# A change to a kernel

A Trainium2 kernel in Tile for eight cores. Each change is traced through the code before it is run; then its result is given, and at the end why.

## The inputs

From the reference program:

~~~python
kernel_name = 'mk_adj_preln_d4_adj_r2_abf3d5'
~~~

The reference program's inputs, by name, type and shape, before any split over the cores:

~~~text
x: bfloat16 [3327, 256]
adj: bfloat16 [3327, 3327]
L1_gnn_W_sa: bfloat16 [256, 256]
L1_gnn_a_sa: bfloat16 [1, 512]
L1_gnn_W_gcnb: bfloat16 [256, 256]
L1_gnn_b_gcnb: bfloat16 [256]
L1_gnn_Wa: bfloat16 [1, 512]
L1_gnn_ba: bfloat16 [1]
L1_gnn_Wb: bfloat16 [1, 512]
L1_gnn_bb: bfloat16 [1]
L2_gnn_Wq: bfloat16 [256, 256]
L2_gnn_bq: bfloat16 [256]
L2_gnn_Wk: bfloat16 [256, 256]
L2_gnn_bk: bfloat16 [256]
L2_gnn_Wv: bfloat16 [256, 256]
L2_gnn_bv: bfloat16 [256]
L3_gnn_W_stack: bfloat16 [2, 256, 512]
~~~

## The kernel

This version passes the check below. Lines that stand in the diff are not repeated here, as marked.

~~~python
from contextlib import contextmanager
import concourse.bass as bass
from concourse import mybir
F32 = mybir.dt.float32
BF = mybir.dt.bfloat16
ACT = mybir.ActivationFunctionType
ALU = mybir.AluOpType
AX = mybir.AxisListType
N = 3327
D = 256
OWN = 416
# ... lines 12 to 17 stand in the diff
class K:
    def __init__(self, tc, ins, out):
        self.tc, self.nc, self.ins, self.out = tc, tc.nc, ins, out
    def jts(self, c):
# ... lines 22 to 27 stand in the diff
        nc, sb, ins = self.nc, self.const, self.ins
        iota_r = sb.tile([128, 128], F32, name="iota_r")
        iota_c = sb.tile([128, 1], F32, name="iota_c")
        nc.gpsimd.iota(iota_r[:], [[1, 128]], base=0, channel_multiplier=0, allow_small_or_imprecise_dtypes=True)
        nc.gpsimd.iota(iota_c[:], [[0, 1]], base=0, channel_multiplier=1, allow_small_or_imprecise_dtypes=True)
        self.ident = sb.tile([128, 128], BF, name="ident")
# ... lines 34 to 39 stand in the diff
    def load_rows(self):
        nc, ins = self.nc, self.ins
        eng = nc.sync
        pid = eng.partition_id()
        r0 = eng.snap(pid * OWN)
        last = eng.snap((pid * 2911 + 2911) // 7)
        self.x16, self.adjr = [], []
        for t in range(4):
            x = self.const.tile([128, D], BF, name=f"x16_{t}")
            self.x16.append(x)
        for t in range(4):
            n = TW[t] if t < 3 else 31
            eng.dma_start(out=self.x16[t][:n, :], in_=ins["x"][bass.ds(r0 + t * 128, n), :])
        eng.dma_start(out=self.x16[3][31:32, :], in_=ins["x"][bass.ds(last, 1), :])
# ... lines 54 to 60 stand in the diff
            self.adjr.append(a)
    def load_weights(self):
        nc, sb, ins = self.nc, self.const, self.ins
        q = nc.scalar
        def nat(name, ap, pool=None):
            w = (pool or sb).tile([128, 2, ap.shape[1]], BF, name=name)
            q.dma_start(out=w[:], in_=ap.rearrange("(k p) e -> p k e", p=128))
            return w
        def rowb(name, ap1):
            n = ap1.shape[0]
            t = sb.tile([128, n], BF, name=name)
            q.dma_start(out=t[:], in_=ap1.rearrange("(o n) -> o n", o=1).partition_broadcast(128) if False else ap1.unsqueeze(0).broadcast_to([128, n]))
            return t
        def col(name, ap1):
            t = sb.tile([128, 2], BF, name=name)
            q.dma_start(out=t[:], in_=ap1.rearrange("(k p) -> p k", p=128))
            return t
        self.Wsa = nat("Wsa", ins["L1_gnn_W_sa"][:, :])
        self.Wg = sb.tile([128, 2, 258], BF, name="Wg")
        q.dma_start(out=self.Wg[:, :, :256], in_=ins["L1_gnn_W_gcnb"][:, :].rearrange("(k p) e -> p k e", p=128))
        wa, wb = ins["L1_gnn_Wa"][0, :], ins["L1_gnn_Wb"][0, :]
        self.au = col("au", ins["L1_gnn_a_sa"][0, 0:256])
        self.av = col("av", ins["L1_gnn_a_sa"][0, 256:512])
        ca1, cb1 = col("ca1", wa[0:256]), col("cb1", wb[0:256])
        self.ca2, self.cb2 = col("ca2", wa[256:512]), col("cb2", wb[256:512])
        self.bab = sb.tile([128, 2], BF, name="bab")
        q.dma_start(out=self.bab[:, 0:1], in_=ins["L1_gnn_ba"][:].unsqueeze(0).broadcast_to([128, 1]))
        q.dma_start(out=self.bab[:, 1:2], in_=ins["L1_gnn_bb"][:].unsqueeze(0).broadcast_to([128, 1]))
        self.bg = rowb("bg", ins["L1_gnn_b_gcnb"][:])
        self.bv = rowb("bv", ins["L2_gnn_bv"][:])
        self.bqc = col("bqc", ins["L2_gnn_bq"][:])
        Wq = nat("P", ins["L2_gnn_Wq"][:, :], self.Pp)
        self.Wk = nat("Wk", ins["L2_gnn_Wk"][:, :])
        Wv = nat("P", ins["L2_gnn_Wv"][:, :], self.Pp)
        self.W1, W2 = [], []
        for l in range(2):
            w = nat(f"W3_{l}", ins["L3_gnn_W_stack"][l, :, :])
            self.W1.append(w)
            W2.append(w)
        nc.gpsimd.tensor_copy(self.Wg[:, :, 256], ca1[:])
        nc.gpsimd.tensor_copy(self.Wg[:, :, 257], cb1[:])
        self.bqf = sb.tile([128, 2], F32, name="bqf")
# ... lines 103 to 109 stand in the diff
                    nc.tensor.transpose(pv[:, ke, kd * 128:(kd + 1) * 128],
                                        src[:, kd, off + ke * 128:off + ke * 128 + 128], self.ident[:])
            nc.vector.tensor_copy(o[:], pv)
            return o
        WsaT = tr("WsaT", self.Wsa, 0)
        self.WqT = tr("WqT", Wq, 0)
        self.WvT = tr("WvT", Wv, 0)
        self.W2T = [tr(f"W2T_{l}", W2[l], 256) for l in range(2)]
        ps = self.ms()
        av = sb.tile([128, 2, 2], BF, name="avlr")
        nc.gpsimd.tensor_copy(av[:, :, 0], self.au[:])
        nc.gpsimd.tensor_copy(av[:, :, 1], self.av[:])
        for kd in range(2):
            for ke in range(2):
                nc.tensor.matmul(ps[:, kd * 2:kd * 2 + 2], WsaT[:, ke, kd * 128:(kd + 1) * 128], av[:, ke, :],
                                 start=ke == 0, stop=ke == 1)
        wf = sb.tile([128, 2, 2], F32, name="wf")
        nc.vector.tensor_copy(wf[:], ps[:, 0:4].rearrange("p (k c) -> p k c", k=2))
        self.wv = sb.tile([128, 2, 6], BF, name="wv")
        lo = sb.tile([128, 2, 2], F32, name="wlo")
        for c, s in ((0, 1), (2, 0)):
            nc.vector.tensor_copy(self.wv[:, :, c], wf[:, :, s])
            nc.vector.tensor_tensor(lo[:, :, s], wf[:, :, s], self.wv[:, :, c], ALU.subtract)
            nc.vector.tensor_copy(self.wv[:, :, c + 1], lo[:, :, s])
        nc.vector.tensor_copy(self.wv[:, :, 4], self.ca2[:])
        nc.vector.tensor_copy(self.wv[:, :, 5], self.cb2[:])
        self.wlr = sb.tile([128, 2, 2, 128], BF, name="wlr")
        for k in range(2):
            for c in range(2):
                nc.vector.tensor_copy(self.wlr[:, k, c, :], self.wv[:, k, 2 + c:3 + c].broadcast_to([128, 128]))
    def ln(self, x, out, n):
        nc, w = self.nc, self.work
        st = w.tile([128, 6], F32, name="lnst")
        mv = w.tile([128, 2], F32, name="lnmv")
        nc.vector.bn_stats(st[:n], x)
        nc.vector.bn_aggr(mv[:n], st[:n])
        ve = w.tile([128, 1], F32, name="lnve")
# ... lines 147 to 155 stand in the diff
        hTg = [self.gat.tile([128, 8, 2 * TW[c]], BF, name=f"hTg_{c}") for c in range(4)] if with_T else []
        outs = [g[:] for g in hg + hTg]
        with self.tc.collective(replica_groups=[list(range(8))], shared_outs=outs, sems=len(outs)) as cc:
            self.cc, self.nhg, self.nhTg = cc, hg, hTg
            yield
        self.hg, self.hTg = hg, hTg
    def send(self, t, h, hT=None):
        cc = self.cc
        if hT is not None:
            inc = cc.remote_dma_broadcast_einops(self.nhTg[t][:], hT, remote_sem=cc.sems[4 + t], repeat="R d f -> S d R f")
            cc.wait_inc(cc.sems[4 + t], inc, acquire=[self.nhTg[t][:]])
        pat = dict(repeat="R p f -> S p R f") if t < 3 else dict(repeat="R (q p) f -> S (R p) q f", sizes={"p": 16})
        inc = cc.remote_dma_broadcast_einops(self.nhg[t][:], h, remote_sem=cc.sems[t], **pat)
        cc.wait_inc(cc.sems[t], inc, acquire=[self.nhg[t][:]])
    def transpose_own(self, src, n, name):
        nc = self.nc
        ps = self.msb()
        o = self.keep.tile([128, 2, n], BF, name=name, bufs=2 if name.startswith("hT") else 1)
        pv = ps[:, :2 * n].rearrange("p (k i) -> p k i", k=2)
        for k in range(2):
            nc.tensor.transpose(pv[:, k, :], src[:n, k * 128:(k + 1) * 128], self.ident[:n, :n])
        nc.vector.tensor_copy(o[:], pv)
        return o
    def jslice(self, jt):
        c = jt // 8
        return self.hg[c][:, jt - c * 8, :]
    def layer0(self):
        nc, w, tc = self.nc, self.work, self.tc
        with self.exchange(HW, False):
            for t in range(4):
                n = TW[t]
                h = w.tile([128, HW], BF, name=f"h0_{t}", bufs=1)
                nc.vector.memset(h[:, 256:260], 1.0)
                self.ln(self.x16[t][:n, :], h[:n, :256], n)
                self.send(t, h[:n, :])
        self.adjT = self.const.tile([128, NJ, OWN], BF, name="adjT")
        self.maskT = self.big.tile([128, NJ, OWN], BF, name="maskT")
        self.tailc = []
        self.x1 = []
        for t in range(4):
            n = TW[t]
            tcol = self.const.tile([128, 2, 8, 16], BF, name=f"tailc_{t}")
            self.tailc.append(tcol)
            av = self.adjr[t][:n, :].rearrange("i (r x) -> i r x", r=8)
            nc.gpsimd.tensor_copy(tcol[:n], av[:, :, 384:416].rearrange("i r (q p) -> i q r p", q=2))
            for c in range(4):
                jts = self.jts(c)
                ps = self.psT.tile([128, 8, 128], BF, name="pt")
                for ji, jt in enumerate(jts):
                    src = av[:, ji, c * 128:(c + 1) * 128] if c < 3 else tcol[:n, ji, :, :].rearrange("i r p -> i (r p)")
                    nc.tensor.transpose(ps[:, ji, :n], src, self.ident[:n, :n])
                dst = self.adjT[:, jts[0]:jts[-1] + 1, t * 128:t * 128 + n]
                if c % 2 == 0:
                    nc.scalar.copy(dst, ps[:, :len(jts), :n])
# ... lines 210 to 236 stand in the diff
            nc.vector.scalar_tensor_tensor(x1[:n], tm[:n, :256], rd[:n, 0:1], self.x16[t][:n, :], ALU.mult, ALU.add)
            self.x1.append(x1)
            self.publish1(t)
    def publish1(self, t):
        nc, w = self.nc, self.work
        n = TW[t]
        if t == 0:
            self.SLb = self.big.tile([128, OWN], F32, name="SLb")
            self.sm = []
        h = w.tile([128, HW], BF, name=f"h1_{t}", bufs=1)
        nc.vector.memset(h[:, 256:258], 1.0)
        self.ln(self.x1[t][:n], h[:n, :256], n)
        hT = self.transpose_own(h, n, f"hT_{t}")
        ps = self.ms()
        for k in range(2):
            nc.tensor.matmul(ps[:n, 0:6], hT[:, k, :], self.wv[:, k, :], start=k == 0, stop=k == 1)
        s = self.keep.tile([128, 6], F32, name=f"sm_{t}")
        nc.vector.tensor_copy(s[:n], ps[:n, 0:6])
        nc.vector.tensor_tensor(s[:n, 0:1], s[:n, 0:1], s[:n, 1:2], ALU.add)
        nc.vector.tensor_copy(h[:n, 258:259], s[:n, 0:1])
        nc.vector.tensor_tensor(h[:n, 259:260], s[:n, 0:1], h[:n, 258:259], ALU.subtract)
        self.send(t, h[:n, :])
        self.sm.append(s)
        ps = self.ms()
        i = 0
        for k in range(2):
            for c in range(2):
                nc.tensor.matmul(ps[:, :n], self.wlr[:, k, c, :], hT[:, k, :], start=i == 0, stop=i == 3)
                i += 1
        nc.scalar.copy(self.SLb[:, t * 128:t * 128 + n], ps[:, :n])
    def layer1(self):
        nc, w = self.nc, self.work
        SLb, sm = self.SLb, self.sm
        eT = self.maskT
        for c in range(4):
            jts = self.jts(c)
            nj = len(jts)
            sr = w.tile([128, 8], F32, name="sr")
            nc.vector.tensor_tensor(sr[:, :nj], self.hg[c][:, :, 258], self.hg[c][:, :, 259], ALU.add)
# ... lines 276 to 304 stand in the diff
            z2 = w.tile([128, 2], F32, name="z2")
            nc.vector.tensor_tensor(z2[:n], pb[:n, 256:258], sm[t][:n, 4:6], ALU.add)
            nc.vector.tensor_tensor(z2[:n], z2[:n], self.bab[:n], ALU.add)
            a = self.keep.tile([128, 2], F32, name=f"att_{t}")
            nc.scalar.activation(z2[:n], z2[:n], ACT.Tanh, scale=0.5)
            nc.vector.tensor_scalar(a[:n], z2[:n], 0.5, 0.5, ALU.mult, ALU.add)
            g = self.keep.tile([128, 256], F32, name=f"gb_{t}")
            nc.vector.tensor_tensor(g[:n], pb[:n, :256], self.bg[:n], ALU.add)
            nc.vector.tensor_scalar(g[:n], g[:n], a[:n, 1:2], None, ALU.mult)
            at.append(a)
            gb.append(g)
            x1h = self.x1[t]
            nc.gpsimd.tensor_scalar(x1h[:n], x1h[:n], 1.0, 0.5, ALU.mult, ALU.add)
        self.x2 = []
        self.at, self.gb = at, gb
        with self.exchange(D, True):
            self.layer1_rows()
    def layer1_rows(self):
        nc, w = self.nc, self.work
# ... lines 324 to 333 stand in the diff
            nc.scalar.activation(sl[:n], sl[:n], ACT.Exp)
            rden = w.tile([128, 1], F32, name="rden")
            nc.vector.scalar_tensor_tensor(rden[:n], sl[:n], 1e-5, pe[:n, 256:257], ALU.mult, ALU.add)
            nc.vector.reciprocal(rden[:n], rden[:n])
            nc.vector.tensor_tensor(rden[:n], rden[:n], at[t][:n, 0:1], ALU.mult)
            xi = w.tile([128, 256], BF, name="xi")
            nc.scalar.activation(xi[:n], pe[:n, :256], ACT.Copy, scale=rden[:n, 0:1])
            xiT = self.transpose_own(xi, n, f"tsT_{t}")
# ... lines 342 to 348 stand in the diff
            nc.vector.scalar_tensor_tensor(x2[:n], pre[:n], 0.5, self.x1[t][:n], ALU.mult, ALU.add)
            self.x2.append(x2)
            self.publish_att(t, x2, "a", self.WqT, self.Wk, self.bqf, 1.0 / 16.0)
            nc.gpsimd.tensor_tensor(x2[:n], x2[:n], self.bv[:n], ALU.add)
    def publish_att(self, t, x, tag, Wa, Wb, bias, scale):
        n = TW[t]
        if t == 0:
            self.h, self.qp = [], []
        if tag is not None:
            h = self.keep.tile([128, D], BF, name=f"h{tag}_{t}")
            self.ln(x[:n], h[:n, :], n)
        else:
            h = x
        hT = self.transpose_own(h, n, f"hT_{t}")
        self.send(t, h[:n, :], hT[:].rearrange("p k i -> p (k i)"))
        self.h.append(h)
        self.qp.append(self.q_two(t, hT, Wa, Wb, bias, scale))
# ... lines 366 to 429 stand in the diff
            self.nc.tensor.matmul(py[:n, :256], OT[:, k, :n], W[:, k, 0:256], start=k == 0, stop=k == 1)
        return py
    def q_two(self, t, hT, Wa, Wb, bias, scale):
        nc, w = self.nc, self.work
        n = TW[t]
        p1 = self.ms()
        q = w.tile([128, 2, 128], BF, name="q1")
        for e in range(2):
            for k in range(2):
                nc.tensor.matmul(p1[:, e * 128:e * 128 + n], Wa[:, k, e * 128:(e + 1) * 128], hT[:, k, :],
                                 start=k == 0, stop=k == 1)
        for e in range(2):
            if bias is None:
                nc.scalar.copy(q[:, e, :n], p1[:, e * 128:e * 128 + n])
            else:
                nc.scalar.activation(q[:, e, :n], p1[:, e * 128:e * 128 + n], ACT.Identity, bias=bias[:, e:e + 1])
        p2 = self.ms()
        qp = self.keep.tile([128, 2, n], BF, name=f"qp_{t}", bufs=2)
        for e in range(2):
            for k in range(2):
                nc.tensor.matmul(p2[:, e * 128:e * 128 + n], Wb[:, k, e * 128:(e + 1) * 128], q[:, k, :n],
                                 start=k == 0, stop=k == 1)
        nc.vector.tensor_scalar(qp[:], p2[:, :256].rearrange("p (k i) -> p k i", k=2)[:, :, :n], scale, None, ALU.mult)
        return qp
    def layer2(self):
        nc, w = self.nc, self.work
        self.x3 = []
        def finish(t, OT, rinv):
            n = TW[t]
            py = self.proj(OT, n, self.WvT)
            x3 = self.keep.tile([128, D], F32, name=f"xa_{t}")
            nc.vector.scalar_tensor_tensor(x3[:n], py[:n, :256], rinv[:n, 0:1], self.x2[t][:n], ALU.mult, ALU.add)
            self.x3.append(x3)
            self.publish_att(t, x3, "b", self.W1[0], self.W2T[0], None, 1.0)
        with self.exchange(D, True):
            self.attention("add", finish)
    def layer3(self):
        nc, w = self.nc, self.work
        hb = self.h
# ... lines 469 to 475 stand in the diff
            self.publish_att(t, o, None, self.W1[1], self.W2T[1], None, 1.0)
        with self.exchange(D, True):
            self.attention("mul", finish_a)
        hx = self.h
        gl = [self.gat.tile([128, 8, D], BF, name=f"hg_{t}") if t < 3 else self.gat.tile([128, 8, D], BF, name="hTg_0") for t in range(4)]
# ... lines 481 to 487 stand in the diff
            nc.vector.tensor_tensor(o[:n], y[:n], self.x3[t][:n], ALU.add)
            cc = self.cc
            inc = cc.remote_dma_broadcast_einops(gl[t][:n], o[:n, :], remote_sem=cc.sems[t], repeat="R p f -> S p R f")
            cc.wait_inc(cc.sems[t], inc, acquire=[gl[t][:n]])
            out = self.out
            eng = nc.sync
            m = n if t < 3 else 31
            eng.dma_start(out=out[0:7 * OWN, :].rearrange("(r x) d -> x r d", r=7)[t * 128:t * 128 + n], in_=gl[t][:n, 0:7, :])
            eng.dma_start(out=out[7 * OWN + t * 128:7 * OWN + t * 128 + m, :], in_=gl[t][:m, 7, :])
        with self.tc.collective(replica_groups=[list(range(8))], shared_outs=[g[:] for g in gl], sems=4) as self.cc:
            self.attention("mul", finish_b)
    def run(self):
        tc = self.tc
# ... lines 501 to 508 stand in the diff
            self.layer0()
            self.layer1()
            self.layer2()
            self.layer3()
def kernel(tc, ins, outs):
    K(tc, ins, outs[0]).run()
~~~

## The check

Each version is built for the chip and then run in the instruction-level simulator with its race detector on. The run must end, and the outputs must be finite and agree with the reference within bounds. A version can fail by a data race, a semaphore race, a deadlock, NaN or inf, wrong values, a read of memory that it has not written, or a refusal by the build. The simulator fills memory that was never written with NaN and refuses most reads of bytes that still belong to an earlier tile. Tile gives a tile its slot at its first write; tiles of one tag take their slots in the order in which the code first writes them, while other ready work may be reordered; a deadlock over slots is found when the kernel is built.

## Change 1, to the kernel above

~~~diff
--- before.py
+++ after.py
@@ -12,6 +12,8 @@
 TW = [128, 128, 128, 32]
 NJ = 26
 EPS = 1e-5
+GT = [[0, 1, 2, 3, 4, 5, 6], [8, 9, 10, 11, 12, 13, 14], [16, 17, 18, 19, 20, 21, 22], [7, 15, 23, 24, 25]]
+SC = [(i * 512, 512) for i in range(6)] + [(3072, 255)]
 HW = 260
 def input_shard_spec():
     return {}
@@ -22,6 +24,8 @@
         return range(c * 8, c * 8 + 8) if c < 3 else range(24, 26)
     def ms(self):
         return self.psM.tile([128, 512], F32, name="m")
+    def ss(self):
+        return self.psS.tile([128, 512], F32, name="s")
     def msb(self):
         return self.psM.tile([128, 1024], BF, name="m")
     def setup(self):
@@ -34,6 +38,14 @@
         nc.vector.tensor_scalar(self.ident[:], iota_r[:], iota_c[:, 0:1], None, ALU.is_equal)
         self.ident2 = sb.tile([128, 128], BF, name="ident2")
         nc.vector.tensor_scalar(self.ident2[:], iota_r[:], iota_c[:, 0:1], 2.0, ALU.is_equal, ALU.mult)
+        self.identF = sb.tile([128, 128], F32, name="identF")
+        nc.vector.tensor_scalar(self.identF[:], iota_r[:], iota_c[:, 0:1], None, ALU.is_equal)
+        self.G = sb.tile([128, 32], F32, name="G")
+        nc.vector.tensor_reduce(self.G[:], self.identF[:].rearrange("p (g i) -> p i g", g=4), AX.X, ALU.add)
+        self.Gb = sb.tile([128, 32], BF, name="Gb")
+        nc.vector.tensor_copy(self.Gb[:], self.G[:])
+        self.one = sb.tile([1, 1], F32, name="one")
+        nc.vector.memset(self.one[:], 1.0)
         self.pw = sb.tile([128, 2], F32, name="pw")
         nc.vector.memset(self.pw[:, 0:1], -0.5)
         nc.vector.memset(self.pw[:, 1:2], 0.5)
@@ -54,7 +66,10 @@
         for t in range(4):
             n = TW[t] if t < 3 else 31
             a = self.const.tile([128, N + 1], BF, name=f"adjr_{t}")
-            nc.vector.memset(a[:TW[t], N:N + 1], 0.0)
+            if t < 3:
+                nc.vector.memset(a[:, N:N + 1], 0.0)
+            else:
+                nc.gpsimd.memset(a[:], 0.0)
             eng.dma_start(out=a[:n, :N], in_=ins["adj"][bass.ds(r0 + t * 128, n), :])
             if t == 3:
                 eng.dma_start(out=a[31:32, :N], in_=ins["adj"][bass.ds(last, 1), :])
@@ -103,7 +118,7 @@
         nc.gpsimd.tensor_copy(self.bqf[:], self.bqc[:])
         def tr(name, src, off):
             ps = self.msb()
-            o = sb.tile([128, 2, 256], BF, name=name)
+            o = self.work.tile([128, 2, 256], BF, name="PT", bufs=2) if name == "WsaT" else sb.tile([128, 2, 256], BF, name=name)
             pv = ps[:, :512].rearrange("p (e d) -> p e d", e=2)
             for ke in range(2):
                 for kd in range(2):
@@ -147,9 +162,9 @@
         nc.vector.tensor_scalar(ve[:n], mv[:n, 1:2], EPS, None, ALU.add)
         rs = w.tile([128, 1], F32, name="lnrs")
         nc.gpsimd.tensor_tensor(rs[:n], ve[:n], self.pw[:n, 0:1], ALU.pow)
-        nm = w.tile([128, 1], F32, name="lnnm")
-        nc.vector.tensor_scalar(nm[:n], mv[:n, 0:1], rs[:n, 0:1], -1.0, ALU.mult, ALU.mult)
-        nc.scalar.activation(out, x, ACT.Relu, bias=nm[:n, 0:1], scale=rs[:n, 0:1])
+        xm = w.tile([128, D], F32, name="tm")
+        nc.vector.tensor_scalar(xm[:n], x, mv[:n, 0:1], 0.0, ALU.subtract, ALU.max)
+        nc.vector.tensor_scalar(out, xm[:n], rs[:n, 0:1], None, ALU.mult)
     @contextmanager
     def exchange(self, width, with_T):
         hg = [self.gat.tile([128, len(self.jts(c)), width], BF, name=f"hg_{c}") for c in range(4)]
@@ -197,7 +212,7 @@
             tcol = self.const.tile([128, 2, 8, 16], BF, name=f"tailc_{t}")
             self.tailc.append(tcol)
             av = self.adjr[t][:n, :].rearrange("i (r x) -> i r x", r=8)
-            nc.gpsimd.tensor_copy(tcol[:n], av[:, :, 384:416].rearrange("i r (q p) -> i q r p", q=2))
+            nc.gpsimd.tensor_copy(tcol[:], self.adjr[t][:].rearrange("i (r x) -> i r x", r=8)[:, :, 384:416].rearrange("i r (q p) -> i q r p", q=2))
             for c in range(4):
                 jts = self.jts(c)
                 ps = self.psT.tile([128, 8, 128], BF, name="pt")
@@ -210,27 +225,56 @@
                 else:
                     nc.vector.tensor_copy(dst, ps[:, :len(jts), :n])
                 nc.vector.tensor_scalar(self.maskT[:, jts[0]:jts[-1] + 1, t * 128:t * 128 + n], dst, 0.0, None, ALU.is_gt)
+        self.adjTt = self.const.tile([128, 7, 4, 32], BF, name="adjTt")
+        nc.gpsimd.memset(self.adjTt[:], 0.0)
+        for g in range(4):
+            for u, jt in enumerate(GT[g]):
+                nc.gpsimd.tensor_copy(self.adjTt[:, u, g, :], self.adjT[:, jt, 384:416])
         with self.exchange(HW, False):
             self.layer0_rows()
+    def fold(self, dst_ps, parts, cols):
+        for p, o in zip(parts, dst_ps):
+            self.nc.tensor.matmul(o[:32, :cols], self.G[:], p[:, :cols], start=True, stop=True)
+    def tail_mm(self, m, width):
+        nc = self.nc
+        ps = self.ss()
+        for jt in range(NJ):
+            g = jt % 4
+            nc.tensor.matmul(ps[32 * g:32 * g + 32, :width], m[:, jt, 384:416], self.jslice(jt)[:, :width],
+                             start=jt < 4, stop=jt >= NJ - 4, skip_group_check=True)
+        return ps
     def layer0_rows(self):
         nc, w = self.nc, self.work
         for t in range(4):
             n = TW[t]
-            ps = self.psS.tile([128, 1024], F32, name="s")
-            for jt in range(NJ):
-                for o, m in ((0, self.adjT), (512, self.maskT)):
-                    nc.tensor.matmul(ps[:n, o:o + 257], m[:, jt, t * 128:t * 128 + n], self.jslice(jt)[:, :257],
-                                     start=jt == 0, stop=jt == NJ - 1)
+            if t < 3:
+                psa, psm = self.ss(), self.ss()
+                for jt in range(NJ):
+                    for o, m in ((psa, self.adjT), (psm, self.maskT)):
+                        nc.tensor.matmul(o[:n, :257], m[:, jt, t * 128:t * 128 + n], self.jslice(jt)[:, :257],
+                                         start=jt == 0, stop=jt == NJ - 1)
+            else:
+                parts = []
+                for i, m in enumerate((self.maskT, self.adjT)):
+                    pp = self.tail_mm(m, 257)
+                    sp = w.tile([128, 257], F32, name=("part0", "Pt")[i], bufs=1)
+                    if i:
+                        nc.vector.tensor_copy(sp[:], pp[:, :257])
+                    else:
+                        nc.scalar.copy(sp[:], pp[:, :257])
+                    parts.append(sp)
+                psm, psa = self.ms(), self.ms()
+                self.fold((psm, psa), parts, 257)
             nrm = w.tile([128, 1], F32, name="nrm")
             cnt = w.tile([128, 1], F32, name="cnt")
-            nc.vector.tensor_copy(cnt[:n], ps[:n, 768:769])
+            nc.vector.tensor_copy(cnt[:n], psm[:n, 256:257])
             nc.gpsimd.tensor_tensor(nrm[:n], cnt[:n], self.pw[:n, 1:2], ALU.pow)
             nc.vector.tensor_scalar(nrm[:n], nrm[:n], 1e-12, None, ALU.max)
             rn = w.tile([128, 1], F32, name="rn")
             nc.vector.reciprocal(rn[:n], nrm[:n])
             tm = w.tile([128, 257], F32, name="tm")
-            nc.scalar.activation(tm[:n], ps[:n, 512:769], ACT.Copy, scale=rn[:n, 0:1])
-            nc.vector.tensor_tensor(tm[:n], tm[:n], ps[:n, 0:257], ALU.add)
+            nc.scalar.activation(tm[:n], psm[:n, 0:257], ACT.Copy, scale=rn[:n, 0:1])
+            nc.vector.tensor_tensor(tm[:n], tm[:n], psa[:n, 0:257], ALU.add)
             rd = w.tile([128, 1], F32, name="rd")
             nc.vector.reciprocal(rd[:n], tm[:n, 256:257])
             x1 = self.keep.tile([128, D], F32, name=f"xa_{t}")
@@ -276,29 +320,38 @@
             srm = w.tile([128, 8], F32, name="srm")
             nc.gpsimd.tensor_scalar(srm[:, :nj], sr[:, :nj], -0.01, 0.0, ALU.mult, ALU.add)
             for ji, jt in enumerate(jts):
-                z = w.tile([128, OWN], F32, name="z", bufs=2)
+                z = w.tile([128, OWN], F32, name="PT", bufs=2)
                 nc.vector.tensor_scalar(z[:], SLb[:], sr[:, ji:ji + 1], 0.0, ALU.add, ALU.max)
                 e = w.tile([128, OWN], BF, name="e", bufs=2)
                 nc.scalar.activation(e[:], z[:], ACT.Exp, scale=-0.99, bias=srm[:, ji:ji + 1])
                 nc.vector.tensor_tensor(eT[:, jt, :], e[:], self.maskT[:, jt, :], ALU.mult)
-        ps = self.psS.tile([128, 1024], F32, name="s")
+        pa, pb = self.ss(), self.ss()
+        acc = [pa[:, 0:256], pa[:, 256:512], pb[:, 0:256]]
         for c in range(4):
-            for t in range(4):
-                n = TW[t]
+            for t in range(3):
                 for jt in self.jts(c):
-                    nc.tensor.matmul(ps[:n, t * 256:t * 256 + 256], self.adjT[:, jt, t * 128:t * 128 + n],
-                                     self.jslice(jt)[:, :256], start=(jt == 0 and t % 2 == 0), stop=jt == NJ - 1,
-                                     skip_group_check=True)
+                    nc.tensor.matmul(acc[t], self.adjT[:, jt, t * 128:t * 128 + 128], self.jslice(jt)[:, :256],
+                                     start=(jt == 0 and t != 1), stop=jt == NJ - 1, skip_group_check=True)
         tsb = []
-        for t in range(4):
-            n = TW[t]
+        for t in range(3):
             o = self.keep.tile([128, 256], BF, name=f"tsb_{t}")
-            nc.scalar.copy(o[:n], ps[:n, t * 256:t * 256 + 256])
+            nc.scalar.copy(o[:], acc[t])
             tsb.append(o)
+        pp = self.tail_mm(self.adjT, 256)
+        o = self.keep.tile([128, 256], BF, name="tsb_3")
+        nc.scalar.copy(o[:], pp[:, :256])
+        tsb.append(o)
         at, gb = [], []
         for t in range(4):
             n = TW[t]
-            tsT = self.transpose_own(tsb[t], n, f"tsT_{t}")
+            if t < 3:
+                tsT = self.transpose_own(tsb[t], n, f"tsT_{t}")
+            else:
+                pp = self.ms()
+                tsT = self.keep.tile([128, 2, 32], BF, name="tsT_3")
+                for k in range(2):
+                    nc.tensor.matmul(pp[:, k * 32:k * 32 + 32], tsb[3][:, k * 128:(k + 1) * 128], self.Gb[:], start=True, stop=True)
+                nc.vector.tensor_copy(tsT[:], pp[:, :64].rearrange("p (k i) -> p k i", k=2))
             pb = self.ms()
             for k in range(2):
                 nc.tensor.matmul(pb[:n, :258], tsT[:, k, :], self.Wg[:, k, :], start=k == 0, stop=k == 1)
@@ -324,10 +377,17 @@
         sm, at, gb, eT = self.sm, self.at, self.gb, self.maskT
         for t in range(4):
             n = TW[t]
-            pe = self.psS.tile([128, 1024], F32, name="s")
-            for jt in range(NJ):
-                nc.tensor.matmul(pe[:n, :257], eT[:, jt, t * 128:t * 128 + n], self.jslice(jt)[:, :257],
-                                 start=jt == 0, stop=jt == NJ - 1)
+            if t < 3:
+                pe = self.ss()
+                for jt in range(NJ):
+                    nc.tensor.matmul(pe[:n, :257], eT[:, jt, t * 128:t * 128 + n], self.jslice(jt)[:, :257],
+                                     start=jt == 0, stop=jt == NJ - 1)
+            else:
+                pp = self.tail_mm(eT, 257)
+                sp = w.tile([128, 257], F32, name="part0", bufs=1)
+                nc.vector.tensor_copy(sp[:], pp[:, :257])
+                pe = self.ms()
+                self.fold((pe,), (sp,), 257)
             sl = w.tile([128, 1], F32, name="sl")
             nc.vector.tensor_tensor(sl[:n], sm[t][:n, 2:3], sm[t][:n, 3:4], ALU.add)
             nc.vector.tensor_scalar(sl[:n], sl[:n], 0.01, 80.0, ALU.mult, ALU.min)
@@ -342,7 +402,7 @@
             px = self.ms()
             for k in range(2):
                 nc.tensor.matmul(px[:n, :256], xiT[:, k, :], self.Wsa[:, k, :], start=k == 0, stop=k == 1)
-            pre = w.tile([128, 256], F32, name="pre")
+            pre = w.tile([128, 256], F32, name="tm")
             nc.vector.tensor_tensor(pre[:n], px[:n, :256], gb[t][:n], ALU.add)
             nc.scalar.activation(pre[:n], pre[:n], ACT.Tanh, scale=0.5)
             x2 = self.keep.tile([128, D], F32, name=f"xb_{t}")
@@ -366,64 +426,153 @@
     def attention(self, mode, finish):
         nc, w = self.nc, self.work
         hg, hTg, qp = self.hg, self.hTg, self.qp
-        for t in range(4):
-            n = TW[t]
+        for t in range(3):
             P = self.Pp.tile([128, N + 1], BF, name="P")
-            nm = w.tile([128, 4], F32, name="nm")
-            ss = w.tile([128, 4], F32, name="ss")
-            nc.gpsimd.memset(P[:n, N:N + 1], 0.0)
+            nm = w.tile([128, 7], F32, name="nm")
+            ss = w.tile([128, 7], F32, name="ss")
+            nc.gpsimd.memset(P[:, N:N + 1], 0.0)
+            for i, (c0, wd) in enumerate(SC):
+                ps = self.ss()
+                c, hf = i // 2, i % 2
+                o = ps[:] if c < 3 else ps[:, :256]
+                for k in range(2):
+                    nc.tensor.matmul(o, qp[t][:, k, :], self.krhs(hTg, c, hf * 4, hf * 4 + 4, k),
+                                     start=k == 0, stop=(k == 1 and mode == "mul"))
+                if mode == "add":
+                    nc.tensor.matmul(o, self.ident2[:], self.arhs(t, c, hf * 4, hf * 4 + 4), start=False, stop=True)
+                nc.vector.tensor_reduce(nm[:, i:i + 1], ps[:, :wd], AX.X, ALU.max, negate=True)
+                nc.scalar.activation(P[:, c0:c0 + wd], ps[:, :wd], ACT.Exp, bias=nm[:, i:i + 1],
+                                     accum_out=ss[:, i:i + 1])
+            nM = w.tile([128, 1], F32, name="nM")
+            nc.vector.tensor_reduce(nM[:], nm[:], AX.X, ALU.min)
+            cf = w.tile([128, 7], F32, name="cf")
+            nc.scalar.activation(cf[:], nm[:], ACT.Exp, scale=-1.0, bias=nM[:, 0:1])
+            for i, (c0, wd) in enumerate(SC):
+                eng = nc.vector if i < 4 else nc.gpsimd
+                eng.tensor_scalar(P[:, c0:c0 + wd], P[:, c0:c0 + wd], cf[:, i:i + 1], 1.0, ALU.mult, ALU.mult)
+            sc = w.tile([128, 7], F32, name="sc")
+            nc.vector.tensor_tensor(sc[:], cf[:], ss[:], ALU.mult)
+            rinv = w.tile([128, 1], F32, name="rinv")
+            nc.vector.tensor_reduce(rinv[:], sc[:], AX.X, ALU.add)
+            nc.vector.reciprocal(rinv[:], rinv[:])
+            po = self.ms()
             for c in range(4):
-                ps = self.psS.tile([128, 1024], F32, name="s")
-                wd = 1024 if c < 3 else 255
-                for hf in range(2 if c < 3 else 1):
-                    o = ps[:n, hf * 512:(hf + 1) * 512] if c < 3 else ps[:n, :256]
-                    for k in range(2):
-                        if c < 3:
-                            rhs = hTg[c][:, hf * 4:hf * 4 + 4, k * 128:(k + 1) * 128]
-                        else:
-                            rhs = hTg[c][:, :, k * 32:(k + 1) * 32].rearrange("d r (q p) -> d q r p", q=2)
-                        nc.tensor.matmul(o, qp[t][:, k, :], rhs, start=k == 0, stop=(k == 1 and mode == "mul"))
-                    if mode == "add":
-                        if c < 3:
-                            rhs = self.adjr[t][:n, :].rearrange("i (r x) -> i r x", r=8)[:, hf * 4:hf * 4 + 4, c * 128:(c + 1) * 128]
-                        else:
-                            rhs = self.tailc[t][:n].rearrange("i q r p -> i (q r p)")
-                        nc.tensor.matmul(o, self.ident2[:n, :n], rhs, start=False, stop=True)
-                nc.vector.tensor_reduce(nm[:n, c:c + 1], ps[:n, :wd], AX.X, ALU.max, negate=True)
-                nc.scalar.activation(P[:n, c * 1024:c * 1024 + wd], ps[:n, :wd], ACT.Exp, bias=nm[:n, c:c + 1],
-                                     accum_out=ss[:n, c:c + 1])
-            nM = w.tile([128, 1], F32, name="nM")
-            nc.vector.tensor_reduce(nM[:n], nm[:n], AX.X, ALU.min)
-            cf = w.tile([128, 4], F32, name="cf")
-            nc.scalar.activation(cf[:n], nm[:n], ACT.Exp, scale=-1.0, bias=nM[:n, 0:1])
-            sc = w.tile([128, 4], F32, name="sc")
-            nc.vector.tensor_tensor(sc[:n], cf[:n], ss[:n], ALU.mult)
-            rinv = w.tile([128, 1], F32, name="rinv")
-            nc.vector.tensor_reduce(rinv[:n], sc[:n], AX.X, ALU.add)
-            nc.vector.reciprocal(rinv[:n], rinv[:n])
-            po = self.psO.tile([128, 512], F32, name="o")
-            for c in range(4):
-                wd = 1024 if c < 3 else 255
-                Pc = P[:n, c * 1024:c * 1024 + wd]
-                nc.vector.tensor_scalar(Pc, Pc, cf[:n, c:c + 1], None, ALU.mult)
                 jts = self.jts(c)
                 nj = len(jts)
                 pt = self.psT.tile([128, 8, 128], BF, name="pt")
                 for ji, jt in enumerate(jts):
-                    nc.tensor.transpose(pt[:, ji, :n], P[:n, jt * 128:(jt + 1) * 128], self.ident[:n, :n])
+                    nc.tensor.transpose(pt[:, ji, :], P[:, jt * 128:(jt + 1) * 128], self.ident[:])
                 PT = w.tile([128, 8, 128], BF, name="PT", bufs=2)
                 if mode == "mul":
-                    nc.vector.tensor_tensor(PT[:, :nj, :n], pt[:, :nj, :n],
-                                            self.adjT[:, jts[0]:jts[-1] + 1, t * 128:t * 128 + n], ALU.mult)
+                    nc.vector.tensor_tensor(PT[:, :nj], pt[:, :nj], self.adjT[:, jts[0]:jts[-1] + 1, t * 128:t * 128 + 128], ALU.mult)
                 else:
-                    nc.scalar.copy(PT[:, :nj, :n], pt[:, :nj, :n])
+                    nc.scalar.copy(PT[:, :nj], pt[:, :nj])
                 for ji, jt in enumerate(jts):
                     for k in range(2):
-                        nc.tensor.matmul(po[:, k * 128:k * 128 + n], hg[c][:, ji, k * 128:(k + 1) * 128], PT[:, ji, :n],
+                        nc.tensor.matmul(po[:, k * 128:k * 128 + 128], hg[c][:, ji, k * 128:(k + 1) * 128], PT[:, ji, :],
                                          start=(jt == 0 and k == 0), stop=jt == NJ - 1, skip_group_check=True)
             OT = w.tile([128, 2, 128], BF, name="OT")
-            nc.scalar.copy(OT[:, :, :n], po[:, :256].rearrange("p (k i) -> p k i", k=2)[:, :, :n])
+            nc.scalar.copy(OT[:], po[:, :256].rearrange("p (k i) -> p k i", k=2))
             finish(t, OT, rinv)
+        finish(3, *self.attention_tail(mode, hg, hTg, qp[3]))
+    def krhs(self, hTg, c, r0, r1, k):
+        if c < 3:
+            return hTg[c][:, r0:r1, k * 128:(k + 1) * 128]
+        return hTg[c][:, :, k * 32:(k + 1) * 32].rearrange("d r (q p) -> d q r p", q=2)
+    def arhs(self, t, c, r0, r1):
+        if c < 3:
+            return self.adjr[t][:].rearrange("i (r x) -> i r x", r=8)[:, r0:r1, c * 128:(c + 1) * 128]
+        return self.tailc[t][:].rearrange("i q r p -> i (q r p)")
+    def attention_tail(self, mode, hg, hTg, q):
+        nc, w = self.nc, self.work
+        h3t = w.tile([128, 2, 128], BF, name="h3t", bufs=1)
+        for k in range(2):
+            nc.gpsimd.tensor_copy(h3t[:, k, :].rearrange("d (r p) -> d r p", r=8), hTg[3][:, :, k * 32 + 16:k * 32 + 32])
+        banks = [self.ss(), self.ss()]
+        nc.vector.memset(banks[1][96:128, 127:384], -1e30)
+        runs = [(0, 0, g, g, 0, 4) for g in range(3)] + [(0, 128 * c, 3, c, 7, 8) for c in range(3)] + \
+               [(0, 384, 3, 3, 0, 1)] + [(1, 0, g, g, 4, 7) for g in range(3)] + [(1, 0, 3, 3, 1, 2)]
+        first = {}
+        for k in range(3 if mode == "add" else 2):
+            for b, col, g, c, r0, r1 in runs:
+                wd = 128 * (r1 - r0)
+                if b == 1 and c == 3:
+                    wd = 127
+                if k < 2:
+                    lhsT = q[:, k, :]
+                    rhs = self.krhs(hTg, c, r0, r1, k)
+                else:
+                    lhsT = self.ident2[:, :32]
+                    rhs = self.arhs(3, c, r0, r1)
+                if c == 3:
+                    if k < 2:
+                        rhs = hTg[3][:, :, k * 32 + 16 * r0:k * 32 + 16 * r0 + 16]
+                        if wd == 127:
+                            rhs = h3t[:, k, :127]
+                    else:
+                        rhs = rhs[:, r0 * 128:r0 * 128 + wd]
+                st = (b, g) not in first
+                first[(b, g)] = 1
+                nc.tensor.matmul(banks[b][32 * g:32 * g + 32, col:col + wd], lhsT, rhs, start=st,
+                                 stop=k == (2 if mode == "add" else 1), skip_group_check=True)
+        W2 = (512, 384)
+        nmb = w.tile([128, 2], F32, name="nmb")
+        for b in range(2):
+            nc.vector.tensor_reduce(nmb[:, b:b + 1], banks[b][:, :W2[b]], AX.X, ALU.max, negate=True)
+        nm = w.tile([128, 1], F32, name="nmt")
+        nc.vector.tensor_tensor(nm[:], nmb[:, 0:1], nmb[:, 1:2], ALU.min)
+        P = w.tile([128, 896], BF, name="Pt", bufs=1)
+        ss = w.tile([128, 2], F32, name="sst")
+        for b in range(2):
+            nc.scalar.activation(P[:, b * 512:b * 512 + W2[b]], banks[b][:, :W2[b]], ACT.Exp, bias=nm[:, 0:1],
+                                 accum_out=ss[:, b:b + 1])
+        pm = self.ms()
+        nc.tensor.transpose(pm[0:1, :128], nm[:, 0:1], self.identF[:])
+        mrow = w.tile([1, 32], F32, name="mrow")
+        nc.vector.tensor_reduce(mrow[:], pm[0:1, :128].rearrange("o (g i) -> o i g", g=4), AX.X, ALU.min)
+        mrep = w.tile([1, 4, 32], F32, name="mrep")
+        nc.vector.tensor_copy(mrep[:], mrow[:].unsqueeze(1).broadcast_to([1, 4, 32]))
+        pm2 = self.ms()
+        nc.tensor.matmul(pm2[:, 0:1], mrep[:].rearrange("o g i -> o (g i)"), self.one[:], start=True, stop=True)
+        nM = w.tile([128, 1], F32, name="nMt")
+        nc.vector.tensor_copy(nM[:], pm2[:, 0:1])
+        cf = w.tile([128, 1], F32, name="cft")
+        nc.scalar.activation(cf[:], nm[:], ACT.Exp, scale=-1.0, bias=nM[:, 0:1])
+        C = w.tile([128, 32], BF, name="Ct")
+        nc.vector.tensor_scalar(C[:], self.Gb[:], cf[:, 0:1], None, ALU.mult)
+        s2 = w.tile([128, 2], BF, name="s2t")
+        sf = w.tile([128, 1], F32, name="sft")
+        nc.vector.tensor_tensor(sf[:], ss[:, 0:1], ss[:, 1:2], ALU.add)
+        nc.vector.tensor_copy(s2[:, 0:1], sf[:])
+        nc.vector.tensor_tensor(s2[:, 1:2], sf[:], s2[:, 0:1], ALU.subtract)
+        pt = self.psT.tile([128, 8, 128], BF, name="pt")
+        for u in range(7):
+            nc.tensor.transpose(pt[:, u, :], P[:, u * 128:(u + 1) * 128], self.ident[:])
+        PT = w.tile([128, 8, 128], BF, name="PT", bufs=2)
+        if mode == "mul":
+            nc.vector.tensor_tensor(PT[:, :7], pt[:, :7], self.adjTt[:].rearrange("p u g i -> p u (g i)"), ALU.mult)
+        else:
+            nc.scalar.copy(PT[:, :7], pt[:, :7])
+        po = self.ms()
+        for u in range(7):
+            for g in range(4):
+                if u < len(GT[g]):
+                    jt = GT[g][u]
+                    nc.tensor.matmul(po[32 * g:32 * g + 32, :256], PT[:, u, 32 * g:32 * g + 32],
+                                     hg[jt // 8][:, jt % 8, :256], start=u == 0, stop=u == len(GT[g]) - 1,
+                                     skip_group_check=True)
+        op = w.tile([128, 256], BF, name="opt")
+        nc.scalar.copy(op[:], po[:, :256])
+        pc = self.ms()
+        for k in range(2):
+            nc.tensor.matmul(pc[:, k * 32:k * 32 + 32], op[:, k * 128:(k + 1) * 128], C[:], start=True, stop=True)
+        nc.tensor.matmul(pc[:32, 64:66], C[:], s2[:], start=True, stop=True)
+        rinv = w.tile([128, 1], F32, name="rinv")
+        nc.vector.tensor_reduce(rinv[:32], pc[:32, 64:66], AX.X, ALU.add)
+        nc.vector.reciprocal(rinv[:32], rinv[:32])
+        OT = w.tile([128, 2, 128], BF, name="OT")
+        nc.scalar.copy(OT[:, :, :32], pc[:, :64].rearrange("p (k i) -> p k i", k=2))
+        return OT, rinv
     def proj(self, OT, n, W):
         py = self.ms()
         for k in range(2):
@@ -469,7 +618,7 @@
         def finish_a(t, OT, rinv):
             n = TW[t]
             py = self.proj(OT, n, self.W1[0])
-            y = w.tile([128, D], F32, name="y")
+            y = w.tile([128, D], F32, name="tm")
             nc.vector.scalar_tensor_tensor(y[:n], py[:n, :256], rinv[:n, 0:1], hb[t][:n, :], ALU.mult, ALU.add)
             o = self.keep.tile([128, D], BF, name=f"ha_{t}")
             nc.vector.scalar_tensor_tensor(o[:n], y[:n], 0.01, y[:n], ALU.mult, ALU.max)
@@ -481,7 +630,7 @@
         def finish_b(t, OT, rinv):
             n = TW[t]
             py = self.proj(OT, n, self.W1[1])
-            y = w.tile([128, D], F32, name="y")
+            y = w.tile([128, D], F32, name="tm")
             nc.vector.scalar_tensor_tensor(y[:n], py[:n, :256], rinv[:n, 0:1], hx[t][:n, :], ALU.mult, ALU.add)
             nc.vector.scalar_tensor_tensor(y[:n], y[:n], 0.01, y[:n], ALU.mult, ALU.max)
             o = self.keep.tile([128, D], BF, name=f"fin_{t}")
@@ -501,8 +650,8 @@
         with tc.sbuf_pool(name="const", bufs=1) as self.const, tc.sbuf_pool(name="keep", bufs=1) as self.keep, \
              tc.sbuf_pool(name="gat", bufs=2) as self.gat, tc.sbuf_pool(name="big", bufs=1) as self.big, \
              tc.sbuf_pool(name="work", bufs=2) as self.work, tc.sbuf_pool(name="Pp", bufs=2) as self.Pp, \
-             tc.psum_pool(name="psS", bufs=2) as self.psS, tc.psum_pool(name="psT", bufs=2) as self.psT, \
-             tc.psum_pool(name="psO", bufs=1) as self.psO, tc.psum_pool(name="psM", bufs=1) as self.psM:
+             tc.psum_pool(name="psS", bufs=3) as self.psS, tc.psum_pool(name="psT", bufs=2) as self.psT, \
+             tc.psum_pool(name="psM", bufs=3) as self.psM:
             self.setup()
             self.load_rows()
             self.load_weights()
~~~

### Trace

1. Hunks in order.
   - `GT` and `SC` are new tables.
   - `ss()` takes tag "s" as one bank instead of two.
   - `identF`, `G`, `Gb`, `one` are new constants.
   - `adjr_3` is fully zeroed on GpSimd before its loads.
   - `WsaT` and `z` move into tag "PT"; `xm`, `pre` and `y` move into tag "tm".
   - `ln` does subtract/max and then a multiply on VectorE instead of a ScalarE Relu.
   - `tcol` copies 128 rows, and `adjTt` is added.
   - `tail_mm` packs the 32-row tail into four column quadrants and `fold` sums them; layer0_rows and layer1_rows use both, layer1 only `tail_mm`.
   - `attention` works in seven chunks, six 512 wide and the last 255, for three row tiles, and `attention_tail` serves the fourth.
   - The pools become psS 3, psT 2, psM 3; psO goes.

2. PSUM space. psS 3×2 KiB, psT 2×(8·128·2 = 2 KiB), psM 3×2 KiB. That is 3+2+3 = 8 banks, exactly what exists.

3. SBUF space, in 32-byte units per partition.
   - Added: identF 512, G 128, Gb 64, one 32, adjTt 1792, part0 1056, Pt 1792, h3t 512, opt 1024, Ct 128, mrow 256, mrep 1024, seven small pairs 448. Sum 8768.
   - Removed: WsaT 1024, z 3328, lnnm 64, pre 2048, y 2048. Sum 8512.
   - Net +256.
   - Totals from printed names: const 69728, keep about 29056, gat about 53700, big 23296, work about 21728, Pp 13312. That comes to about 210820 against about 208 KiB usable. About 2.1 KiB is left, less whatever tags the left-out lines hold. Those lines are short, so it fits on what is printed, though not by much.

4. Constants. `G` reduces identF viewed as "p i g", so G[p,i] = 1 where p mod 32 = i. `fold` computes G.T @ p over 128 partitions, the sum of four quadrants, both operands F32. `parts` is built in the order mask, adj and folded to `(psm, psa)`; the orders agree.

5. `tail_mm`. jt 0..3 start quadrants 0..3, jt 4 adds to quadrant 0, and jt 22..25 stop quadrants 2, 3, 0, 1. Does one start wipe another quadrant? The Trainium skill's PSUM page puts the zero region at bank × written quadrant, and calls groups in different quadrants independent. The output starts 0/32/64/96 are legal column tiles. M=32 (384:416) and K=128. All 128 rows are written before `sp` copies `pp[:, :257]`.

6. layer1. `acc[1]` shares pa with `acc[0]`. At c=0, t=0, jt=0 starts and clears the bank; t=1 then finds clear bits and overwrites. pb gets its own start at t=2. `pb` is rebound only after the three `acc` copies. `tsb_3` has 128 partial rows, and the Gb matmul yields [128 d, 32 i], the layout `tsT` needs. Tag "tsT_3" has the same shape in both uses.

7. `adjr_3` rows 32..127 are now read by `ident2[:, :32]` and by the `tcol` copy. Who writes them? `nc.gpsimd.memset(a[:], 0.0)` does, and Tile orders the overlapping DMAs after it. Rows 0..30 and 31 come from the two loads; column 3327 stays 0.

8. attention, t<3. i=0 is c=0, hf=0; i=5 is c=2, hf=1 at columns 2560..3071; i=6 is c=3 with wd 255 at 3072. Column 3327 is memset by GpSimd. The rescale covers the same seven ranges, split at disjoint columns between VectorE and GpSimd; P is in SBUF, so GpSimd is allowed. `po` starts once at jt=0, k=0, and k=1 overwrites on clear bits.

9. attention_tail coverage. In bank 0, quadrants 0..2 get jt g·8+0..3 at 0..511; quadrant 3 gets jt 7, 15, 23 at 0, 128, 256 and jt 24 at 384. In bank 1, quadrants 0..2 get jt g·8+4..6 at 0..383; quadrant 3 gets jt 25 at 0..126. These match GT[g][u] at column 128u. Does `[:, :384]` read unwritten bytes in quadrant 3? `memset(banks[1][96:128, 127:384], -1e30)` fills 127..383.

10. Does the later start on quadrant 3 of bank 1 destroy that fill? The skill says `first_mm` clears bits, not data, and no matmul names columns 127..383, so the fill stays. Tile orders VectorE and TensorE on the same bank. In bank 0 quadrant 3, jt 7 starts at k=0; jt 15, 23 and 24 overwrite on clear bits; k=1 (and the identity matmul in "add") accumulates.

11. Operands. `q[:, k, :]` is [128,32]. For c=3, r0=0, hTg[3] columns k·32..+15 give order (r p), 128 wide. For r0=1, `h3t[:, k, :127]` is the same order for q=1, written by the GpSimd copy. The `tailc` slices 0:128 and 128:255 agree. The last element, rank 7 p 15, is the pad, and it is left out.

12. Softmax merge. nm = min(−max0, −max1). The fill gives exp = 0, with no inf. The F32 transpose puts nm into one row, the min over g gives −(global max), and the K=1 matmul with `one` spreads it back. cf = exp(−nm + nM) is at most 1. Numerator and denominator both use the BF16 `C`, and s2 carries high and low halves, so rounding of C cancels.

13. P·V. `pt[:, u]` holds (g i) columns. PT multiplies `adjTt`, zeroed for the missing u of g=3. hg index jt//8, jt%8 for 24 and 25 gives hg[3][0], [1]. In g=3 only u 0..4 are multiplied, and its pad column is 0. The `pc` starts clear bits only, so earlier columns stay readable. `OT` and `rinv` match `finish(t, OT, rinv)`.

14. Generations. `hg, hTg, qp` are taken as locals before `publish_att` at t=0 resets `self.qp`; `qp[3]` is the old tile.

15. Slot deadlock. psS: banks[1] is first written by the memset, before banks[0]; three slots serve two live tiles. psM: in the tail fold psm and psa are live together, then released at `tm` before publish1. pm, pm2, po, pc each release through a reader that needs no later "m" tile. "PT": WsaT's readers end in load_weights. "tm": in layer0_rows, `tm` ends at x1 and `xm` follows. No cycle appears.

16. `ln`. max(x−mean, 0)·rs equals relu of the normalised value because rs > 0. bf16 `x` and F32 pointer scalars are legal on VectorE.

17. Weighing. No fault was met. The riskiest new access is the full-width reduce of banks[1], closed by the -1e30 memset together with bit-only clearing. Residual risks are the SBUF margin and builder rules not visible here. A pass is expected.

Verdict before the run: it passes the check (chance of passing: 77 in 100).

### Result

The version passed the check.

## Why change 1 passed

A near version read memory that it had not written, or went out of bounds:

~~~text
concourse.bass_interp.WorkerFailure: Worker process crashed during simulation: 1 (exit code 1), 2 (exit code 1), 3 (exit code 1), 4 (exit code 1), 5 (exit code 1), 6 (exit code 1), 7 (exit code 1), 8 (exit code 1)
Worker 1 raised RuntimeError: Attempt to read data for sbuf tensor tailc_3_452 (id: 84) accessed memory that's partially uninitialized
(The other workers' errors are in this exception's `raised`, and on stderr.)
~~~

From that version to this one:

~~~diff
--- before.py
+++ after.py
@@ -213,5 +213,5 @@
             self.tailc.append(tcol)
             av = self.adjr[t][:n, :].rearrange("i (r x) -> i r x", r=8)
-            nc.gpsimd.tensor_copy(tcol[:n], av[:, :, 384:416].rearrange("i r (q p) -> i q r p", q=2))
+            nc.gpsimd.tensor_copy(tcol[:], self.adjr[t][:].rearrange("i (r x) -> i r x", r=8)[:, :, 384:416].rearrange("i r (q p) -> i q r p", q=2))
             for c in range(4):
                 jts = self.jts(c)
~~~

The easiest place to break was the widening of the tail tile's reads from 32 rows to 128. In "add" mode `attention_tail` multiplies `self.ident2[:, :32]`, a 128-row operand, with `self.arhs(3, c, r0, r1)`, and for c=3 that returns `self.tailc[t][:]`, also 128 rows. `tailc_3` has one writer, the GpSimd copy in layer0. In the near version it reads `nc.gpsimd.tensor_copy(tcol[:n], ...)` with n = TW[3] = 32, so rows 32 to 127 are never written. The message names exactly that: a read of `tailc_3_452` that is "partially uninitialized". `ident2` is zero there, but a zero weight does not excuse the read.

The passing version writes `tcol[:]` from `self.adjr[t][:]`. That source is itself whole only because `nc.gpsimd.memset(a[:], 0.0)` fills all 128 rows of `adjr_3` before the loads fill rows 0 to 31. The same memset covers the direct `adjr[3]` reads for c < 3. The rule, that every byte a matmul operand names must have been written, comes from the check's statement and the message. Another full-height read, `banks[1][:, :384]`, is covered by the matmuls and the -1e30 memset of quadrant 3.

The trace in hindsight. The forecast was right. Step 7 decided it: it names the 128-row reads through `ident2[:, :32]`, the `tcol` copy and the memset behind it.

Step 15 holds: the memset does write `banks[1]` before `banks[0]`, and three slots serve the two. A third "s" tile can still be live from the preceding row tile, and three slots hold that too.

Step 12 overstates one point: `cf` differs between the four quadrants and each value in `C` rounds on its own, so only the part of the rounding common to the quadrants cancels. The rest stayed within the check's bounds.

Step 3's reserve for left-out lines is empty, since every line marked in the listing stands in the diff. Its work total is also 1024 bytes short: the printed work tiles come to 22752, so about 1.1 KiB is left, not 2.1. The result settles that the space suffices. It also settles the builder-rule doubt of step 17. Values on a chip were not run.

To carry over. When a matmul operand is widened from the valid rows to all 128 partitions, follow each tile it reads back to its writer and check that the writer covers every partition, even where the other operand is zero.
